# A change to a kernel

A Trainium2 kernel in Tile for eight cores. Each change is traced through the code before it is run; then its result is given, and at the end why.

## The inputs

From the reference program:

~~~python
kernel_name = 'mk_seq_preln_d1_jaxref_r8_ee266e'
~~~

The reference program's inputs, by name, type and shape, before any split over the cores:

~~~text
L0_attn_x: bfloat16 [16, 256, 256]
L0_attn_w_q_down: bfloat16 [192, 256]
L0_attn_q_norm_w: bfloat16 [192]
L0_attn_w_q_nope: bfloat16 [2048, 192]
L0_attn_w_q_rope: bfloat16 [1024, 192]
L0_attn_w_kv_down: bfloat16 [64, 256]
L0_attn_kv_norm_w: bfloat16 [64]
L0_attn_w_k_nope: bfloat16 [2048, 64]
L0_attn_w_v_up: bfloat16 [2048, 64]
L0_attn_w_k_rope: bfloat16 [64, 256]
L0_attn_w_o: bfloat16 [256, 2048]
L0_ffn_up_kernel: bfloat16 [256, 1024]
L0_ffn_up_bias: bfloat16 [1024]
L0_ffn_down_kernel: bfloat16 [1024, 256]
L0_ffn_down_bias: bfloat16 [256]
~~~

## The kernel

This version passes the check below.

~~~python
from contextlib import ExitStack
import numpy as np
import ml_dtypes
import concourse.bass as bass
import concourse.tile as tile
from concourse import mybir
from concourse.kernels.custom_comms.mesh import tile_mesh_allgather_device
from concourse.libnrt import PhysicalAddress, get_dma_mask_from_physical, logical_to_physical_core_id
ALL = ("core_a", "core_b", "hbm")
GROUPS = [list(range(8))]
F32 = mybir.dt.float32
BF = mybir.dt.bfloat16
I32 = mybir.dt.int32
U16 = mybir.dt.uint16
AF = mybir.ActivationFunctionType
OP = mybir.AluOpType
AX = mybir.AxisListType
SHIFT = 55.0
GELU = "gelu_apprx_tanh_and_others"
SCALE = 192.0 ** -0.5
def input_shard_spec():
    return {
        "L0_attn_x": (ALL, None, None),
        "L0_attn_w_v_up": (ALL, None),
        "L0_attn_w_o": (None, ALL),
        "L0_ffn_up_kernel": (None, ALL),
        "L0_ffn_down_kernel": (ALL, None),
    }
def _tables():
    inv = 1.0 / 10000.0 ** (np.arange(0, 64, 2, dtype=np.float32) / 64.0)
    fr = np.arange(256, dtype=np.float32)[:, None] * inv[None, :]
    cos, sin = np.cos(fr), np.sin(fr)
    q = np.stack([np.tile(cos.T, (4, 1)), np.tile(sin.T, (4, 1))], axis=1)
    k = np.stack([cos.reshape(2, 128, 32), sin.reshape(2, 128, 32)], axis=0)
    k = k.transpose(2, 1, 0, 3)
    k = np.ascontiguousarray(k).astype(np.float32).reshape(128, 128)
    first = np.concatenate([np.eye(128).astype(ml_dtypes.bfloat16).view(np.float32), k], axis=1)
    return np.ascontiguousarray(first), q.astype(ml_dtypes.bfloat16)
def kernel(tc, ins, outs):
    nc = tc.nc
    out = outs[0]
    x = ins["L0_attn_x"]
    cst_np, qtab_np = _tables()
    cst_d = nc.inline_tensor(cst_np, name="cst")
    qtab_d = nc.inline_tensor(qtab_np, name="qtab")
    with (
        tc.sbuf_pool(name="const", bufs=1) as cp,
        tc.sbuf_pool(name="work", bufs=2) as wk,
        ExitStack() as stack,
    ):
        early = ExitStack()
        banks = {}
        for name in ("o", "m0", "m1"):
            banks[name] = stack.enter_context(tc.psum_pool(name=f"ps_{name}", bufs=1))
        for name in ("s0", "s1", "s2", "s3"):
            banks[name] = early.enter_context(tc.psum_pool(name=f"ps_{name}", bufs=1))
        def C(shape, dt, name):
            return cp.tile(shape, dt, name=name)
        def bank(i, shape, dt, name):
            return banks[i].tile(shape, dt, name=name, tag="p")
        turn = [0]
        held = [None]
        def psm(shape, dt, name):
            turn[0] ^= 1
            return bank(held[0] or ("m1", "m0")[turn[0]], shape, dt, name)
        def pso(shape, dt, name):
            return bank("o", shape, dt, name)
        cst = C([128, 192], F32, "cst")
        ident = cst[:, 0:64].bitcast(BF)
        ktab = cst[:, 64:192].rearrange("p (t c d) -> p t c d", t=2, c=2)
        x_sb = C([128, 4, 256], BF, "x_sb")
        natq = C([96, 2, 256], BF, "natq")
        natk = C([128, 256], BF, "natk")
        wqp = C([128, 3104], BF, "wq")
        wq = wqp[:, 0:3072].rearrange("p (h e q) -> p h e q", h=8, e=2)
        wk_ = C([128, 8, 2, 64], BF, "wk_")
        wr = C([128, 8, 192], BF, "wr")
        qtab = C([128, 2, 256], BF, "qtab_sb")
        nw = C([128, 256], BF, "nw")
        upb = C([8, 128], BF, "upb")
        upw = C([128, 2, 128], BF, "upw")
        dnw = C([128, 256], BF, "dnw")
        wv = C([128, 2, 64], BF, "wv")
        wo = C([128, 2, 256], BF, "wo")
        dbias = C([128, 256], BF, "dbias")
        def row(name, n):
            return ins[name][:].rearrange("(a b) -> a b", a=1).broadcast_to([128, n])
        xr = x[:, :, :].rearrange("b (s p) h -> p (b s) h", p=128)
        nc.sync.dma_start(out=x_sb[:, 0:2, :], in_=xr[:, 0:2, :])
        nc.scalar.dma_start(out=cst[:], in_=cst_d[:, :])
        nc.sync.dma_start(out=natq[:], in_=ins["L0_attn_w_q_down"][:, :].rearrange("(a p) h -> p a h", p=96))
        nc.sync.dma_start(out=natk[0:64, :], in_=ins["L0_attn_w_kv_down"][:, :])
        nc.sync.dma_start(out=natk[64:128, :], in_=ins["L0_attn_w_k_rope"][:, :])
        nc.sync.dma_start(out=wr[:], in_=ins["L0_attn_w_q_rope"][:, :].rearrange("(r j) q -> r j q", j=8))
        nc.sync.dma_start(out=x_sb[:, 2:4, :], in_=xr[:, 2:4, :])
        nc.sync.dma_start(out=wq, in_=ins["L0_attn_w_q_nope"][:, :].rearrange("(h p e) q -> p h e q", p=128, e=2))
        nc.sync.dma_start(out=wk_[:], in_=ins["L0_attn_w_k_nope"][:, :].rearrange("(h p e) q -> p h e q", p=128, e=2))
        nc.gpsimd.dma_start(out=nw[:, 0:192], in_=row("L0_attn_q_norm_w", 192))
        nc.gpsimd.dma_start(out=nw[:, 192:256], in_=row("L0_attn_kv_norm_w", 64))
        nc.gpsimd.dma_start(out=dnw[:], in_=ins["L0_ffn_down_kernel"][:, :])
        nc.gpsimd.dma_start(out=upw[:], in_=ins["L0_ffn_up_kernel"][:, :].rearrange("(k p) f -> p k f", p=128))
        nc.sync.dma_start(out=qtab[:], in_=qtab_d[:, :, :])
        nc.sync.dma_start(out=wo[:], in_=ins["L0_attn_w_o"][:, :].rearrange("(k p) v -> p k v", p=128))
        nc.sync.dma_start(out=wv[:], in_=ins["L0_attn_w_v_up"][:, :].rearrange("(h v) l -> v h l", v=128))
        nc.sync.dma_start(out=upb[:], in_=ins["L0_ffn_up_bias"][:].rearrange("(a b) -> a b", a=8))
        nc.sync.dma_start(out=dbias[:], in_=row("L0_ffn_down_bias", 256))
        nshift = C([128, 1], F32, "nshift")
        eps5 = C([128, 1], F32, "eps5")
        eps6 = C([128, 1], F32, "eps6")
        nhalf = C([128, 4], F32, "nhalf")
        ones = C([128, 1], BF, "ones")
        kt_tok = C([128, 4, 129], BF, "kt_tok")
        st = C([128, 4, 6], F32, "st")
        mv = C([128, 4, 2], F32, "mv")
        rs1 = C([128, 4], F32, "rs1")
        xn = C([128, 4, 256], BF, "xn")
        xnT = C([128, 2, 512], BF, "xnT")
        cqT = C([96, 2, 512], BF, "cqT")
        Kp = C([128, 512], BF, "Kp")
        ss = C([128, 4, 2], F32, "ss")
        rr = C([128, 4, 2], F32, "rr")
        wT = C([128, 2, 320], BF, "wT")
        junk = C([128, 256], BF, "junk")
        R = C([96, 2, 2, 16, 4, 8], BF, "R")
        M = C([96, 2, 1024], BF, "M")
        vcol = C([128, 8], F32, "vcol")
        pack = C([128, 768], BF, "pack")
        pall = C([128, 8, 768], BF, "pall")
        heads, Qps, abs_, t1s, t3s = [], [], [], [], []
        for b in range(2):
            heads.append(C([128, 16, 256], BF, f"Qp{b}"))
            Qps.append(heads[b][:].rearrange("p (g h) q -> p h g q", h=4))
            abs_.append(C([128, 2, 4, 256], BF, f"ab{b}"))
            t1s.append(C([128, 4, 256], BF, f"t1{b}"))
            t3s.append(C([128, 4, 256], BF, f"t3{b}"))
        def rsqrt_cols(dst, src, n, eps):
            nc.vector.tensor_scalar(dst, src, eps, None, op0=OP.add)
            nc.gpsimd.tensor_tensor(dst, dst, nhalf[:, 0:n], op=OP.pow)
        def rsqrt_act(dst, src, n, eps):
            lt = wk.tile([128, n], F32, name="lt")
            nc.scalar.activation(lt[:], src, AF.Ln, bias=(eps5 if eps == 1e-5 else eps6)[:], scale=1.0)
            nc.scalar.activation(dst, lt[:], AF.Exp, scale=-0.5)
        def ln1_stats(b, parts=(0, 1)):
            for i in parts:
                t = 2 * b + i
                nc.vector.bn_stats(st[:, t, :], x_sb[:, t, :])
                nc.vector.bn_aggr(mv[:, t, :], st[:, t, :])
        def ln1_rsqrt(b):
            rsqrt_act(rs1[:, 2 * b:2 * b + 2], mv[:, 2 * b:2 * b + 2, 1], 2, 1e-5)
        def ln1_apply(b):
            for t in (2 * b, 2 * b + 1):
                nc.vector.tensor_scalar(xn[:, t, :], x_sb[:, t, :], mv[:, t, 0:1], rs1[:, t:t + 1], op0=OP.subtract, op1=OP.mult)
        def down_weights():
            for kk in range(2):
                p = bank(("s0", "s1")[kk], [128, 320], BF, "wTp")
                cs = slice(kk * 128, kk * 128 + 128)
                for a in range(2):
                    nc.tensor.transpose(p[:, a * 96:a * 96 + 96], natq[:, a, cs], ident[0:96, 0:96])
                nc.tensor.transpose(p[:, 192:320], natk[:, cs], ident)
                nc.scalar.copy(wT[:, kk, :], p[:])
        def x_transposed(b):
            p = bank("m0", [128, 2, 256], BF, "xnTp")
            for i in range(2):
                for kk in range(2):
                    nc.tensor.transpose(p[:, kk, i * 128:i * 128 + 128], xn[:, 2 * b + i, kk * 128:kk * 128 + 128], ident)
            nc.vector.tensor_copy(xnT[:, :, b * 256:b * 256 + 256], p[:])
        def proj_mm(b, bk):
            pr = pso([128, 2, 512], F32, "pr")
            prs = [pr[:, i, 0:256] for i in range(2)]
            pk = bank(bk, [128, 2, 64], F32, "prk")
            for i in range(2):
                t = 2 * b + i
                for kk in range(2):
                    nc.tensor.matmul(prs[i], lhsT=xnT[:, kk, t * 128:t * 128 + 128], rhs=wT[:, kk, 0:256], start=(kk == 0), stop=(kk == 1))
            for i in range(2):
                t = 2 * b + i
                for kk in range(2):
                    nc.tensor.matmul(pk[:, i, :], lhsT=xnT[:, kk, t * 128:t * 128 + 128], rhs=wT[:, kk, 256:320], start=(kk == 0), stop=(kk == 1))
            return prs, pk
        def proj_norm(b, prs):
            for i in range(2):
                t = 2 * b + i
                nc.scalar.activation(junk[:, 0:192], prs[i][:, 0:192], AF.Square, scale=192.0 ** -0.5, accum_out=ss[:, t, 0:1])
                nc.scalar.activation(junk[:, 192:256], prs[i][:, 192:256], AF.Square, scale=0.125, accum_out=ss[:, t, 1:2])
            s2 = ss[:, 2 * b:2 * b + 2, :].rearrange("p t c -> p (t c)")
            r2 = rr[:, 2 * b:2 * b + 2, :].rearrange("p t c -> p (t c)")
            rsqrt_act(r2, s2, 4, 1e-6)
        def rope_k(b, pk):
            m1 = wk.tile([128, 2, 2, 32], F32, name="m1")
            m2 = wk.tile([128, 2, 2, 32], F32, name="m2")
            for i in range(2):
                prk = pk[:, i, :].rearrange("p (a d) -> p a d", a=2)
                cosb = ktab[:, i, 0:1, :].broadcast_to([128, 2, 32])
                sinb = ktab[:, i, 1:2, :].broadcast_to([128, 2, 32])
                nc.vector.tensor_tensor(m1[:, i], prk, cosb, op=OP.mult)
                nc.vector.tensor_tensor(m2[:, i], prk, sinb, op=OP.mult)
            kk_ = kt_tok[:, 2 * b:2 * b + 2, :]
            nc.gpsimd.tensor_tensor(kk_[:, :, 0:32], m1[:, :, 0, :], m2[:, :, 1, :], op=OP.subtract)
            nc.gpsimd.tensor_tensor(kk_[:, :, 32:64], m1[:, :, 1, :], m2[:, :, 0, :], op=OP.add)
        cqs = [C([128, 192], BF, f"cq{t}") for t in range(4)]
        def latents_q(b, prs):
            for i in range(2):
                nc.vector.scalar_tensor_tensor(cqs[2 * b + i][:], prs[i][:, 0:192], rr[:, 2 * b + i, 0:1], nw[:, 0:192], op0=OP.mult, op1=OP.mult)
        def latents_qT(b, p2):
            for i in range(2):
                for c in range(2):
                    nc.tensor.transpose(p2[:, c, i * 128:i * 128 + 128], cqs[2 * b + i][:, c * 96:c * 96 + 96], ident)
            nc.vector.tensor_copy(cqT[:, :, b * 256:b * 256 + 256], p2[:])
        def latents_kv(b, prs):
            for i in range(2):
                t = 2 * b + i
                nc.vector.scalar_tensor_tensor(kt_tok[:, t, 64:128], prs[i][:, 192:256], rr[:, t, 1:2], nw[:, 192:256], op0=OP.mult, op1=OP.mult)
        def keys(b, p3):
            for i in range(2):
                nc.tensor.transpose(p3[:, i * 128:i * 128 + 128], kt_tok[:, 2 * b + i, 0:128], ident)
            nc.scalar.copy(Kp[:, b * 256:b * 256 + 256], p3[:])
        def rope_weights_mm(c, bk):
            pb = bank(bk, [96, 8, 128], BF, "pb")
            for j in range(8):
                nc.tensor.transpose(pb[:, j, :], wr[:, j, c * 96:c * 96 + 96], ident)
            return pb
        def rope_weights_out(c, a, pb, copy):
            sv = pb[:].rearrange("p j (h a d) -> p a h d j", h=16, a=2)
            copy(R[:, c, a], sv[:, a])
        def absorbed_weights(c, bk):
            pa = bk()
            for J in range(8):
                for e in range(2):
                    for h2 in range(2):
                        ps = slice(64 * h2, 64 * h2 + 64)
                        o = J * 384 + e * 192 + c * 96
                        nc.tensor.matmul(pa[h2][:, J * 64:J * 64 + 64], lhsT=wqp[ps, o:o + 128], rhs=wk_[ps, J, e, :], start=(e == 0), stop=(e == 1))
            Mv = M[:, c, :].rearrange("p (j h l) -> p j h l", j=8, h=2)
            for h2 in range(2):
                nc.scalar.copy(Mv[:, :, h2, :], pa[h2][0:96, :].rearrange("p (j l) -> p j l", j=8))
        def rope_mm(b, g, dst):
            bs = slice(b * 256, b * 256 + 256)
            for a in range(2):
                for c in range(2):
                    l = R[:, c, a, 4 * g:4 * g + 4].rearrange("p h d j -> p (h d j)")
                    nc.tensor.matmul(dst[:, a, :], lhsT=l, rhs=cqT[:, c, bs], start=(c == 0), stop=(c == 1))
            return dst
        def rope_out(b, g, dst):
            nc.scalar.copy(abs_[b][:, :, g, :], dst)
        def rope_rot(b, g2, eng=None, fast=False):
            gs = slice(2 * g2, 2 * g2 + 2)
            A, B = abs_[b][:, 0, gs, :], abs_[b][:, 1, gs, :]
            t1, t3 = t1s[b], t3s[b]
            cosb = qtab[:, 0:1, :].broadcast_to([128, 2, 256])
            sinb = qtab[:, 1:2, :].broadcast_to([128, 2, 256])
            t2 = wk.tile([128, 2, 256], BF, name="t2")
            t4 = wk.tile([128, 2, 256], BF, name="t4")
            Q = Qps[b]
            eng = eng or nc.vector
            def place(a, e, ta, tb, op):
                for h4 in range(4):
                    ps = slice(32 * h4, 32 * h4 + 32)
                    dst = Q[32 * a:32 * a + 32, h4, gs, :]
                    if h4 == 0:
                        e.tensor_tensor(ta[:, gs], ta[:, gs], tb[:], op=op)
                    (nc.gpsimd if fast and h4 % 2 else nc.sync).dma_start(out=dst, in_=ta[ps, gs])
            nc.vector.tensor_tensor(t1[:, gs], A, cosb, op=OP.mult)
            nc.vector.tensor_tensor(t2[:], B, sinb, op=OP.mult)
            place(0, nc.vector, t1, t2, OP.subtract)
            eng.tensor_tensor(t3[:, gs], B, cosb, op=OP.mult)
            eng.tensor_tensor(t4[:], A, sinb, op=OP.mult)
            place(1, eng, t3, t4, OP.add)
        def latent_mm(b, jj, dst):
            bs = slice(b * 256, b * 256 + 256)
            for j in range(2):
                J = jj * 2 + j
                for c in range(2):
                    nc.tensor.matmul(dst[:, j, :], lhsT=M[:, c, J * 128:J * 128 + 128], rhs=cqT[:, c, bs], start=(c == 0), stop=(c == 1))
            return dst
        def latent_out(b, jj, dst, copy):
            Q2 = Qps[b][:, :, jj, :].rearrange("p (j e) q -> p e j q", e=2)
            for e in range(2):
                copy(Q2[64:128, e], dst[64 * e:64 * e + 64])
        def latent_pair_out(b, p, dst, copy):
            Q2 = Qps[b][:, :, 2 * p:2 * p + 2, :].rearrange("p (j e) g q -> p e g j q", e=2)
            for e in range(2):
                copy(Q2[64:128, e], dst[64 * e:64 * e + 64])
        wt_ = C([128, 16, 32], BF, "wt_")
        wa = C([128, 16, 32], BF, "wa")
        qa = C([128, 16, 32], BF, "qa")
        hi = C([128, 512], BF, "hi")
        lo = C([128, 512], BF, "lo")
        lo2 = C([128, 512], BF, "lo2")
        g4 = C([128, 16, 32], BF, "g4")
        g5 = C([128, 4, 128], BF, "g5")
        sclb = C([128, 16], BF, "sclb")
        iscb = C([128, 16], BF, "iscb")
        g5f = g5[:].rearrange("p a b -> p (a b)").bitcast(U16)
        wtf = wt_[:].rearrange("p a b -> p (a b)").bitcast(U16)
        def quant_a():
            pq = bank("s0", [128, 4, 128], BF, "pq")
            for kk in range(2):
                nc.tensor.transpose(pq[:, 2 + kk, :], dnw[:, kk * 128:kk * 128 + 128], ident)
            for kk in range(2):
                nc.tensor.transpose(pq[:, kk, :], upw[:, kk, :], ident)
            nc.vector.tensor_copy(wt_[:].rearrange("p a b -> p (a b)"), pq[:].rearrange("p a b -> p (a b)"))
        amax = C([128, 16], F32, "amax")
        isc = C([128, 16], F32, "isc")
        p2e = C([128, 16], F32, "p2e")
        def quant_b():
            nc.vector.tensor_scalar(wa[:].rearrange("p a b -> p (a b)").bitcast(U16), wtf, 0x7FFF, None, op0=OP.bitwise_and)
            nc.vector.tensor_reduce(amax[:], wa[:], axis=AX.X, op=OP.max)
        def quant_b2():
            nc.vector.tensor_scalar(amax[:], amax[:], 1e-30, None, op0=OP.max)
            nc.vector.tensor_scalar(p2e[:].bitcast(I32), amax[:].bitcast(I32), 0x7F800000, None, op0=OP.bitwise_and)
            nc.vector.tensor_scalar(sclb[:], p2e[:], 0.25, None, op0=OP.mult)
            nc.vector.reciprocal(isc[:], sclb[:])
            nc.vector.tensor_copy(iscb[:], isc[:])
            nc.gpsimd.tensor_tensor(qa[:], wa[:], iscb[:].unsqueeze(2).broadcast_to([128, 16, 32]), op=OP.mult)
        def quant_c():
            qf = qa[:].rearrange("p a b -> p (a b)")
            nc.vector.tensor_scalar(lo[:], qf, 0.25, 0.5, op0=OP.is_ge, op1=OP.mult)
            nc.vector.tensor_scalar(lo2[:], qf, 0.75, 0.5, op0=OP.is_ge, op1=OP.mult)
            nc.vector.tensor_scalar(hi[:], qf, 1.0, None, op0=OP.max)
            nc.vector.tensor_scalar(hi[:].bitcast(U16), hi[:].bitcast(U16), 0x20, None, op0=OP.add)
            nc.vector.tensor_scalar(hi[:].bitcast(U16), hi[:].bitcast(U16), 0xFFC0, None, op0=OP.bitwise_and)
            nc.vector.tensor_scalar(hi[:], hi[:], 6.0, -1.0, op0=OP.min, op1=OP.add)
            nc.vector.tensor_scalar(g5f, wtf, 0x8000, None, op0=OP.bitwise_and)
            nc.gpsimd.tensor_tensor(lo[:], lo[:], lo2[:], op=OP.add)
            nc.gpsimd.tensor_tensor(hi[:], hi[:], lo[:], op=OP.add)
            nc.gpsimd.tensor_tensor(g4[:], hi[:].rearrange("p (a b) -> p a b", a=16), sclb[:].unsqueeze(2).broadcast_to([128, 16, 32]), op=OP.mult)
        def quant_sign():
            nc.vector.tensor_tensor(g5f, g5f, g4[:].rearrange("p a b -> p (a b)").bitcast(U16), op=OP.bitwise_or)
        def quant_d(pz):
            for kk in range(4):
                nc.tensor.transpose(pz[:, kk, :], g5[:, kk, :], ident)
            nc.vector.tensor_copy(pack[:, 0:512], pz[:].rearrange("p a b -> p (a b)"))
        woT = C([128, 2, 256], BF, "woT")
        def value_weights_a(pw):
            for h in range(2):
                for kk in range(2):
                    nc.tensor.transpose(pw[:, h, kk * 128:kk * 128 + 128], wo[:, kk, h * 128:h * 128 + 128], ident)
            nc.vector.tensor_copy(woT[:], pw[:])
        def value_weights_b(pn):
            nc.tensor.matmul(pn[0:64, :], lhsT=wv[:, 0, :], rhs=woT[:, 0, :], start=True, stop=True)
            nc.tensor.matmul(pn[64:128, :], lhsT=wv[:, 1, :], rhs=woT[:, 1, :], start=True, stop=True)
            nc.vector.tensor_copy(pack[:, 512:768], pn[:])
        def up_bias(vps):
            nc.tensor.transpose(vps[:], upb[:], ident[0:8, 0:8])
            nc.vector.tensor_copy(vcol[:], vps[:])
        warm = C([128, 512], BF, "warm")
        def keep_warm(n, bk="m1"):
            pwm = bank(bk, [128, 512], F32, "pwm")
            for _ in range(n):
                nc.tensor.matmul(pwm[:], lhsT=warm[:, 0:128], rhs=warm[:], start=True, stop=True)
        ET = mybir.EngineType
        stack.enter_context(tc.manual_schedule(engines={ET.PE, ET.Activation, ET.DVE, ET.Pool}))
        nc.scalar.preload_act_table_set("natural_log_exp_and_others")
        nc.vector.memset(warm[:], 0.0)
        nc.gpsimd.memset(ones[:], 1.0)
        nc.vector.memset(eps5[:], 1e-5)
        nc.vector.memset(eps6[:], 1e-6)
        nc.vector.memset(nshift[:], -SHIFT)
        nc.vector.memset(wqp[:, 3072:3104], 0.0)
        nc.gpsimd.memset(kt_tok[:, :, 128:129], 1.0)
        nc.gpsimd.memset(nhalf[:], -0.5)
        V = nc.vector.tensor_copy
        A = nc.scalar.copy
        HB = [128, 2, 256]
        keep_warm(5)
        ln1_stats(0)
        ln1_rsqrt(0)
        ln1_apply(0)
        down_weights()
        keep_warm(1)
        x_transposed(0)
        ln1_stats(1, (0,))
        pb0 = rope_weights_mm(0, "s2")
        prs0, pk0 = proj_mm(0, "s3")
        for a in range(2):
            rope_weights_out(0, a, pb0, V)
        ln1_stats(1, (1,))
        quant_a()
        pb1 = rope_weights_mm(1, "s1")
        proj_norm(0, prs0)
        for a in range(2):
            rope_weights_out(1, a, pb1, A)
        keep_warm(2)
        latents_q(0, prs0)
        latents_qT(0, bank("m0", [96, 2, 256], BF, "p2"))
        latents_kv(0, prs0)
        rope_k(0, pk0)
        ln1_rsqrt(1)
        r0 = rope_mm(0, 0, bank("s2", HB, F32, "pr2")[:])
        r1 = rope_mm(0, 1, bank("m1", HB, F32, "pr2")[:])
        rope_out(0, 0, r0)
        rope_out(0, 1, r1)
        def m_pair():
            t = pso([128, 2, 512], F32, "pa")
            return [t[:, 0], t[:, 1]]
        absorbed_weights(0, m_pair)
        quant_b()
        rope_rot(0, 0, fast=True)
        absorbed_weights(1, lambda: [bank(n, [128, 512], F32, "pa")[:] for n in ("s0", "s3")])
        keys(0, bank("s1", [128, 256], BF, "p3"))
        ln1_apply(1)
        value_weights_a(bank("m0", [128, 2, 256], BF, "pw"))
        r2 = rope_mm(0, 2, bank("s2", HB, F32, "pr2")[:])
        r3 = rope_mm(0, 3, bank("m1", HB, F32, "pr2")[:])
        l0 = latent_mm(0, 0, bank("s0", HB, F32, "pl")[:])
        l1 = latent_mm(0, 1, bank("s3", HB, F32, "pl")[:])
        latent_out(0, 0, l0, A)
        latent_out(0, 1, l1, A)
        rope_out(0, 2, r2)
        rope_out(0, 3, r3)
        x_transposed(1)
        quant_b2()
        prs1, pk1 = proj_mm(1, "m0")
        rope_k(1, pk1)
        rope_rot(0, 1, fast=True)
        early.close()
        ps_s_stack = ExitStack()
        ps_s = ps_s_stack.enter_context(tc.psum_pool(name="ps_s", bufs=2, reuse_waits="tile"))
        rl = C([128, 2, 4, 2, 4], F32, "rl")
        x2 = C([128, 4, 256], F32, "x2")
        xn2 = C([128, 4, 256], BF, "xn2")
        xn2T = C([128, 2, 512], BF, "xn2T")
        y = C([128, 4, 256], BF, "y")
        OT0 = C([128, 8, 256], BF, "OT0")
        OT1 = C([128, 8, 256], BF, "OT1")
        OTs = (OT0, OT1)
        Ps = {}
        Ons = {}
        def S(k, kt):
            b, g2, hp = k // 4, k % 4 // 2, k % 2
            if kt == 0:
                Ps[k] = wk.tile([128, 2, 2, 2, 256], BF, name="P", bufs=4)
            sc = ps_s.tile([128, 2, 512], F32, name="sc", tag="s")
            for i in range(2):
                nc.tensor.matmul(
                    sc[:, i, :].rearrange("p (g q) -> p g q", g=2), lhsT=Kp[:, b * 256 + kt * 128:b * 256 + kt * 128 + 128],
                    rhs=Qps[b][:, 2 * hp + i, 2 * g2:2 * g2 + 2, :],
                    start=True, stop=True,
                )
            nc.scalar.activation(Ps[k][:, kt].rearrange("p h g q -> p (h g q)"), sc[:].rearrange("p h q -> p (h q)"), AF.Exp, bias=nshift[:], scale=SCALE)
        def AV(k, alloc=None):
            b, P = k // 4, Ps[k]
            Ons[k] = wk.tile([128, 2, 4, 64], BF, name="On", bufs=3)
            o = (alloc or pso)([128, 2, 512], F32, "o")
            ov = o[:, :, 0:260].rearrange("p t (h l) -> p t h l", h=4)
            for qt in range(2):
                for gi in range(2):
                    for hi_ in range(2):
                        for kt in range(2):
                            nc.tensor.matmul(
                                ov[:, qt, 2 * gi + hi_, :], lhsT=P[:, kt, hi_, gi, qt * 128:qt * 128 + 128],
                                rhs=kt_tok[:, 2 * b + kt, 64:129], start=(kt == 0), stop=(kt == 1),
                            )
            r = rl[:, b, k % 4, :, :]
            nc.vector.reciprocal(r, ov[:, :, :, 64])
            nc.vector.tensor_tensor(Ons[k][:], ov[:, :, :, 0:64], r.unsqueeze(3).broadcast_to([128, 2, 4, 64]), op=OP.mult)
        def T(k, bk=None, copy=None):
            b, g2, hp = k // 4, k % 4 // 2, k % 2
            pt = bank(bk, [128, 2, 2, 128], BF, "pt") if bk else psm([128, 2, 2, 128], BF, "pt")
            for gi in range(2):
                for qt in range(2):
                    nc.tensor.transpose(pt[:, gi, qt, :], Ons[k][:, qt, 2 * gi:2 * gi + 2, :].rearrange("p h l -> p (h l)"), ident)
            OTv = OTs[b][:].rearrange("p (g h) q -> p g h q", h=2)
            (copy or nc.vector.tensor_copy)(OTv[:, 2 * g2:2 * g2 + 2, hp, :], pt[:].rearrange("p j a q -> p j (a q)"))
        st2 = C([128, 4, 6], F32, "st2")
        mv2 = C([128, 4, 2], F32, "mv2")
        rs2 = C([128, 4], F32, "rs2")
        def oproj_mm(po, b, qt, J, first, last):
            nc.tensor.matmul(po, lhsT=OTs[b][:, J, qt * 128:qt * 128 + 128], rhs=pall[:, J, 512:768], start=first, stop=last)
        def residual_mm(po, b):
            for qt in range(2):
                nc.tensor.matmul(po[:, qt, :], lhsT=ident, rhs=x_sb[:, 2 * b + qt, :], start=(qt == 0), stop=False)
        def oproj_group(po, k):
            g2, hp = k % 4 // 2, k % 2
            for qt in range(2):
                for gi in range(2):
                    oproj_mm(po[:, qt, :], k // 4, qt, 4 * g2 + 2 * gi + hp, False, k % 4 == 3 and gi == 1 and qt == 1)
        def ln2_stats(b, po, rsqrt=rsqrt_cols):
            for qt in range(2):
                nc.vector.bn_stats(st2[:, 2 * b + qt, :], po[:, qt, :])
            for t in (2 * b, 2 * b + 1):
                nc.vector.bn_aggr(mv2[:, t, :], st2[:, t, :])
            rsqrt(rs2[:, 2 * b:2 * b + 2], mv2[:, 2 * b:2 * b + 2, 1], 2, 1e-5)
        def ln2_apply(b, po):
            for qt in range(2):
                t = 2 * b + qt
                nc.vector.tensor_scalar(xn2[:, t, :], po[:, qt, :], mv2[:, t, 0:1], rs2[:, t:t + 1], op0=OP.subtract, op1=OP.mult)
        def residual(b, po):
            nc.vector.tensor_tensor(x2[:, 2 * b:2 * b + 2, :], po[:], dbias[:].unsqueeze(1).broadcast_to([128, 2, 256]), op=OP.add)
        def ln2_T(b, bk, copy=None):
            p = bank(bk, [128, 2, 256], BF, "xnTp2")
            for qt in range(2):
                for kk in range(2):
                    nc.tensor.transpose(p[:, kk, qt * 128:qt * 128 + 128], xn2[:, 2 * b + qt, kk * 128:kk * 128 + 128], ident)
            (copy or V)(xn2T[:, :, b * 256:b * 256 + 256], p[:])
        hTs = [C([128, 8, 256], BF, f"hT{b}") for b in range(2)]
        def up(b, f2, alloc):
            bs = slice(b * 256, b * 256 + 256)
            pu = alloc(HB, F32, "pu")
            for i in range(2):
                f = 2 * f2 + i
                for kk in range(2):
                    nc.tensor.matmul(pu[:, i, :], lhsT=pall[:, f, kk * 128:kk * 128 + 128], rhs=xn2T[:, kk, bs], start=(kk == 0), stop=(kk == 1))
            return pu
        def gelu(b, f2, pu):
            for i in range(2):
                f = 2 * f2 + i
                nc.scalar.activation(hTs[b][:, f, :], pu[:, i, :], AF.Gelu_apprx_tanh, bias=vcol[:, f:f + 1], scale=1.0)
        yalls = [C([128, 8, 256], BF, f"yall{t}") for t in range(4)]
        def finish(b, qt):
            t = 2 * b + qt
            nc.vector.tensor_tensor(yalls[t][:, 0, :], pds[b, qt][:], x2[:, t, :], op=OP.add)
        S(0, 0)
        proj_norm(1, prs1)
        S(0, 1)
        latents_q(1, prs1)
        latents_kv(1, prs1)
        S(1, 0)
        l2 = latent_mm(0, 2, bank("m1", HB, F32, "pl")[:])
        l3 = latent_mm(0, 3, bank("m0", HB, F32, "pl")[:])
        latent_out(0, 2, l2, A)
        latent_out(0, 3, l3, A)
        latents_qT(1, pso([96, 2, 256], BF, "p2"))
        S(1, 1)
        r01 = pso([128, 2, 2, 256], F32, "pr2")
        for i in range(2):
            rope_mm(1, i, r01[:, i])
        quant_c()
        value_weights_b(bank("m0", [128, 256], F32, "pn"))
        nc.vector.tensor_copy(abs_[1][:, :, 0:2, :].rearrange("p a g q -> p g a q"), r01[:])
        S(2, 0)
        r2 = rope_mm(1, 2, bank("m1", HB, F32, "pr2")[:])
        r3 = rope_mm(1, 3, bank("m0", HB, F32, "pr2")[:])
        rope_out(1, 2, r2)
        quant_sign()
        S(2, 1)
        quant_d(pso([128, 4, 128], BF, "pz"))
        rope_out(1, 3, r3)
        rope_rot(1, 0, fast=True)
        S(3, 0)
        l0 = latent_mm(1, 0, bank("m1", HB, F32, "pl")[:])
        AV(0)
        l1 = latent_mm(1, 1, bank("m0", HB, F32, "pl")[:])
        latent_out(1, 0, l0, A)
        latent_out(1, 1, l1, A)
        keys(1, bank("m1", [128, 256], BF, "p3"))
        S(3, 1)
        rope_rot(1, 1, fast=True)
        tile_mesh_allgather_device(tc, pall[:], pack[:], "R p f -> S p R f", replica_groups=GROUPS)
        AV(1)
        l2 = latent_mm(1, 2, bank("m0", HB, F32, "pl")[:])
        S(4, 0)
        T(0, "m1")
        latent_out(1, 2, l2, V)
        S(4, 1)
        l3 = latent_mm(1, 3, bank("m1", HB, F32, "pl")[:])
        latent_out(1, 3, l3, A)
        AV(2)
        S(5, 0)
        T(1, "m0")
        S(5, 1)
        AV(3)
        S(6, 0)
        AV(4)
        S(6, 1)
        T(2, "m1")
        up_bias(bank("m0", [128, 8], BF, "vps"))
        S(7, 0)
        T(3, "m1")
        AV(5)
        S(7, 1)
        po0 = bank("m0", HB, F32, "po")
        residual_mm(po0, 0)
        oproj_group(po0, 0)
        T(4, "m1")
        AV(6)
        oproj_group(po0, 1)
        AV(7, lambda shape, dt, name: ps_s.tile(shape, dt, name=name, tag="s"))
        oproj_group(po0, 2)
        oproj_group(po0, 3)
        ps_s_stack.close()
        for name in ("s0", "s1", "s2", "s3"):
            banks[name] = stack.enter_context(tc.psum_pool(name=f"ps_{name}b", bufs=1, reuse_waits="tile"))
        T(5, "m1", A)
        T(6, "s0", A)
        po1 = bank("s2", HB, F32, "po")
        residual_mm(po1, 1)
        oproj_group(po1, 4)
        ok0 = C([128, 64], BF, "ok0")
        ok = C([128, 64], BF, "ok")
        okp = C([128, 1], BF, "okp")
        flag = C([1, 1], I32, "flag")
        rlf = rl[:].rearrange("p a b c d -> p (a b c d)")
        nc.gpsimd.tensor_scalar(ok0[:], rlf, 1e-36, None, op0=OP.is_ge)
        ln2_stats(0, po0, rsqrt_act)
        T(7, "s1", A)
        nc.scalar.preload_act_table_set(GELU)
        oproj_group(po1, 5)
        nc.vector.scalar_tensor_tensor(ok[:], rlf, 1e28, ok0[:], op0=OP.is_le, op1=OP.mult)
        nc.vector.tensor_reduce(okp[:], ok[:], axis=AX.X, op=OP.min)
        ln2_apply(0, po0)
        oproj_group(po1, 6)
        pf = bank("m1", [1, 1], F32, "pf")
        nc.tensor.matmul(pf[:], lhsT=okp[:], rhs=ones[:], start=True, stop=True)
        nc.vector.tensor_scalar(flag[:], pf[:], 127.5, None, op0=OP.is_lt)
        ln2_T(0, "s3")
        oproj_group(po1, 7)
        ln2_stats(1, po1)
        unsafe = nc.values_load(flag[0:1, 0:1], min_val=0, max_val=1, skip_runtime_bounds_check_because="a comparison's result is 0 or 1")
        with tc.If(unsafe != 0, preferred_fallthrough_block=False):
            pox = [po0, po1]
            for b in range(2):
                for qt in range(2):
                    nc.tensor.matmul(pox[b][:, qt, :], lhsT=ident, rhs=warm[:, 0:256], start=(qt == 0), stop=False)
            with tc.For_i(0, 8, 1) as J:
                for b in range(2):
                    Ox = wk.tile([128, 2, 2, 64], BF, name="Ox")
                    for e in range(2):
                        sc = pso([128, 2, 512], F32, "sx")[:, 0, :].rearrange("p (t q) -> p t q", t=2)
                        mx = wk.tile([128, 2], F32, name="mx")
                        dn = wk.tile([128, 2], F32, name="dn")
                        Px = wk.tile([128, 2, 256], BF, name="Px")
                        q = heads[b][:, bass.ds(J * 2 + e, 1), :].rearrange("p a q -> p (a q)")
                        for qt in range(2):
                            nc.tensor.matmul(sc[:, qt, :], lhsT=q[:, qt * 128:qt * 128 + 128], rhs=Kp[:, b * 256:b * 256 + 256], start=True, stop=True)
                        nc.vector.tensor_reduce(mx[:], sc, axis=AX.X, op=OP.max)
                        nc.vector.tensor_scalar(mx[:], mx[:], -SCALE, None, op0=OP.mult)
                        for qt in range(2):
                            nc.scalar.activation(Px[:, qt, :], sc[:, qt, :], AF.Exp, bias=mx[:, qt:qt + 1], scale=SCALE, accum_out=dn[:, qt:qt + 1])
                        nc.vector.reciprocal(dn[:], dn[:])
                        PxT = wk.tile([128, 2, 256], BF, name="PxT")
                        px = bank("s0", [128, 2, 256], BF, "px")
                        for qt in range(2):
                            for kt in range(2):
                                nc.tensor.transpose(px[:, kt, qt * 128:qt * 128 + 128], Px[:, qt, kt * 128:kt * 128 + 128], ident)
                        nc.vector.tensor_copy(PxT[:], px[:])
                        ox = bank("s1", [128, 2, 64], F32, "ox")
                        for qt in range(2):
                            for kt in range(2):
                                nc.tensor.matmul(ox[:, qt, :], lhsT=PxT[:, kt, qt * 128:qt * 128 + 128], rhs=kt_tok[:, 2 * b + kt, 64:128], start=(kt == 0), stop=(kt == 1))
                        nc.vector.tensor_tensor(Ox[:, :, e, :], ox[:], dn[:].unsqueeze(2).broadcast_to([128, 2, 64]), op=OP.mult)
                    OTx = wk.tile([128, 256], BF, name="OTx")
                    px = bank("s0", [128, 256], BF, "px")
                    for qt in range(2):
                        nc.tensor.transpose(px[:, qt * 128:qt * 128 + 128], Ox[:, qt].rearrange("p e l -> p (e l)"), ident)
                    nc.vector.tensor_copy(OTx[:], px[:])
                    for qt in range(2):
                        nc.tensor.matmul(pox[b][:, qt, :], lhsT=OTx[:, qt * 128:qt * 128 + 128], rhs=pall[:, bass.ds(J, 1), 512:768].rearrange("p a v -> p (a v)"), start=False, stop=False)
            for b in range(2):
                for qt in range(2):
                    nc.tensor.matmul(pox[b][:, qt, :], lhsT=ident, rhs=x_sb[:, 2 * b + qt, :], start=False, stop=(qt == 1))
            for b in range(2):
                ln2_stats(b, pox[b], rsqrt_act)
            ln2_apply(0, pox[0])
            ln2_T(0, "s3", A)
            nc.scalar.preload_act_table_set(GELU)
        ln2_apply(1, po1)
        pds = {}
        def down(b, qt, fs, bk=None):
            if bk:
                pds[b, qt] = bank(bk, [128, 256], F32, "pd")
            for f in fs:
                nc.tensor.matmul(pds[b, qt][:], lhsT=hTs[b][:, f, qt * 128:qt * 128 + 128], rhs=pall[:, f, 256:512], start=(f == 0), stop=(f == 7))
        def up_gelu(b, f2, bk):
            gelu(b, f2, up(b, f2, lambda *a: bank(bk, *a)))
        for f2 in range(4):
            up_gelu(0, f2, ("m1", "s3", "s0", "s1")[f2])
        down(0, 0, range(4), "m1")
        ln2_T(1, "o")
        residual(0, po0)
        residual(1, po1)
        down(0, 1, range(4), "s3")
        up_gelu(1, 0, "s0")
        down(0, 0, range(4, 8))
        up_gelu(1, 1, "s1")
        up_gelu(1, 2, "s2")
        down(0, 1, range(4, 8))
        up_gelu(1, 3, "m0")
        for qt in range(2):
            finish(0, qt)
        for qt in range(2):
            down(1, qt, range(8), ("o", "m1")[qt])
            finish(1, qt)
        shared = [yl[:, 1:8] for yl in yalls]
        with tc.collective(replica_groups=GROUPS, shared_outs=shared, sems=4) as tcc:
            for arm in tc.SwitchCoreId([ET.Pool, ET.SP], n=128):
                rank = arm.logical % 8
                home = arm.logical - rank
                def phys(r):
                    return logical_to_physical_core_id(home + r, arm.node_id_4, trn_type="TRN2")
                root = phys(0)
                if rank == 0:
                    tcc.wait_entry_barrier(synchronizes=shared)
                for t, yl in enumerate(yalls):
                    b, qt = t // 2, t % 2
                    if rank:
                        pa = PhysicalAddress.from_phys(root, node_id=arm.node_id_4)
                        tcc.remote_dma(
                            yl[:, rank], yl[:, 0], remote_sem=tcc.sems[t], pid=pa.pnc, routing_id=pa.rid,
                            dma_engine_mask=get_dma_mask_from_physical(arm.pa.phys, root),
                        )
                    else:
                        total = sum(bin(get_dma_mask_from_physical(phys(r), root)).count("1") for r in range(1, 8))
                        tcc.wait_inc(tcc.sems[t], total, acquire=[yl[:, 1:8]])
                        nc.sync.dma_start(out=out[b::2, qt * 128:qt * 128 + 128, :].rearrange("r p h -> p r h"), in_=yl[:])
~~~

## The check

Each version is built for the chip and then run in the instruction-level simulator with its race detector on. The run must end, and the outputs must be finite and agree with the reference within bounds. A version can fail by a data race, a semaphore race, a deadlock, NaN or inf, wrong values, a read of memory that it has not written, or a refusal by the build. The simulator fills memory that was never written with NaN and refuses most reads of bytes that still belong to an earlier tile. Tile gives a tile its slot at its first write; tiles of one tag take their slots in the order in which the code first writes them, while other ready work may be reordered; a deadlock over slots is found when the kernel is built.

## Change 1, to the kernel above

~~~diff
--- before.py
+++ after.py
@@ -222,17 +222,18 @@
         def rope_weights_out(c, a, pb, copy):
             sv = pb[:].rearrange("p j (h a d) -> p a h d j", h=16, a=2)
             copy(R[:, c, a], sv[:, a])
-        def absorbed_weights(c, bk):
-            pa = bk()
-            for J in range(8):
+        def absorbed_mm(c, hf, dst):
+            pv = dst.rearrange("p (h j l) -> p h j l", h=2, j=4)
+            for j in range(4):
+                J = 4 * hf + j
                 for e in range(2):
                     for h2 in range(2):
                         ps = slice(64 * h2, 64 * h2 + 64)
                         o = J * 384 + e * 192 + c * 96
-                        nc.tensor.matmul(pa[h2][:, J * 64:J * 64 + 64], lhsT=wqp[ps, o:o + 128], rhs=wk_[ps, J, e, :], start=(e == 0), stop=(e == 1))
-            Mv = M[:, c, :].rearrange("p (j h l) -> p j h l", j=8, h=2)
-            for h2 in range(2):
-                nc.scalar.copy(Mv[:, :, h2, :], pa[h2][0:96, :].rearrange("p (j l) -> p j l", j=8))
+                        nc.tensor.matmul(pv[:, h2, j, :], lhsT=wqp[ps, o:o + 128], rhs=wk_[ps, J, e, :], start=(e == 0), stop=(e == 1))
+        def absorbed_out(c, hf, dst, copy):
+            Mv = M[:, c, hf * 512:hf * 512 + 512].rearrange("p (j h l) -> p h j l", j=4, h=2)
+            copy(Mv, dst[0:96, :].rearrange("p (h j l) -> p h j l", h=2, j=4))
         def rope_mm(b, g, dst):
             bs = slice(b * 256, b * 256 + 256)
             for a in range(2):
@@ -240,8 +241,8 @@
                     l = R[:, c, a, 4 * g:4 * g + 4].rearrange("p h d j -> p (h d j)")
                     nc.tensor.matmul(dst[:, a, :], lhsT=l, rhs=cqT[:, c, bs], start=(c == 0), stop=(c == 1))
             return dst
-        def rope_out(b, g, dst):
-            nc.scalar.copy(abs_[b][:, :, g, :], dst)
+        def rope_out(b, g, dst, copy=None):
+            (copy or nc.scalar.copy)(abs_[b][:, :, g, :], dst)
         def rope_rot(b, g2, eng=None, fast=False):
             gs = slice(2 * g2, 2 * g2 + 2)
             A, B = abs_[b][:, 0, gs, :], abs_[b][:, 1, gs, :]
@@ -390,29 +391,30 @@
         r1 = rope_mm(0, 1, bank("m1", HB, F32, "pr2")[:])
         rope_out(0, 0, r0)
         rope_out(0, 1, r1)
-        def m_pair():
-            t = pso([128, 2, 512], F32, "pa")
-            return [t[:, 0], t[:, 1]]
-        absorbed_weights(0, m_pair)
+        pm = [bank(n, [128, 512], F32, "pa")[:] for n in ("s0", "s3")]
+        for c in range(2):
+            absorbed_mm(c, 0, pm[c])
+        for c in range(2):
+            absorbed_out(c, 0, pm[c], A)
         quant_b()
         rope_rot(0, 0, fast=True)
-        absorbed_weights(1, lambda: [bank(n, [128, 512], F32, "pa")[:] for n in ("s0", "s3")])
+        po2 = pso([128, 2, 512], F32, "pa")
+        for c in range(2):
+            absorbed_mm(c, 1, po2[:, c])
         keys(0, bank("s1", [128, 256], BF, "p3"))
-        ln1_apply(1)
-        value_weights_a(bank("m0", [128, 2, 256], BF, "pw"))
         r2 = rope_mm(0, 2, bank("s2", HB, F32, "pr2")[:])
+        l0 = latent_mm(0, 0, bank("m0", HB, F32, "pl")[:])
+        l1 = latent_mm(0, 1, bank("s3", HB, F32, "pl")[:])
         r3 = rope_mm(0, 3, bank("m1", HB, F32, "pr2")[:])
-        l0 = latent_mm(0, 0, bank("s0", HB, F32, "pl")[:])
-        l1 = latent_mm(0, 1, bank("s3", HB, F32, "pl")[:])
         latent_out(0, 0, l0, A)
         latent_out(0, 1, l1, A)
-        rope_out(0, 2, r2)
-        rope_out(0, 3, r3)
-        x_transposed(1)
-        quant_b2()
-        prs1, pk1 = proj_mm(1, "m0")
-        rope_k(1, pk1)
-        rope_rot(0, 1, fast=True)
+        for c in range(2):
+            absorbed_out(c, 1, po2[:, c], A)
+        rope_out(0, 2, r2, V)
+        rope_out(0, 3, r3, V)
+        rope_rot(0, 1, nc.gpsimd, fast=True)
+        value_weights_a(bank("m0", [128, 2, 256], BF, "pw"))
+        ln1_apply(1)
         early.close()
         ps_s_stack = ExitStack()
         ps_s = ps_s_stack.enter_context(tc.psum_pool(name="ps_s", bufs=2, reuse_waits="tile"))
@@ -511,8 +513,12 @@
             t = 2 * b + qt
             nc.vector.tensor_tensor(yalls[t][:, 0, :], pds[b, qt][:], x2[:, t, :], op=OP.add)
         S(0, 0)
+        S(0, 1)
+        x_transposed(1)
+        quant_b2()
+        prs1, pk1 = proj_mm(1, "m0")
+        rope_k(1, pk1)
         proj_norm(1, prs1)
-        S(0, 1)
         latents_q(1, prs1)
         latents_kv(1, prs1)
         S(1, 0)
@@ -561,14 +567,14 @@
         S(5, 1)
         AV(3)
         S(6, 0)
+        S(6, 1)
         AV(4)
-        S(6, 1)
+        S(7, 0)
         T(2, "m1")
         up_bias(bank("m0", [128, 8], BF, "vps"))
-        S(7, 0)
+        S(7, 1)
+        AV(5)
         T(3, "m1")
-        AV(5)
-        S(7, 1)
         po0 = bank("m0", HB, F32, "po")
         residual_mm(po0, 0)
         oproj_group(po0, 0)
~~~

### Trace

1. The diff, in order.
- `absorbed_weights` becomes `absorbed_mm(c, hf, dst)` plus `absorbed_out`. One 2 KiB bank (512 fp32) holds both `h2` halves for four J, where each `h2` had its own bank before.
- `rope_out` takes a `copy`.
- Schedule: `pm` in banks s0 and s3, `po2` in the two banks of "o". `keys(0)` keeps s1, `l0` moves to m0, `l1` stays in s3. `rope_out(0,2)` and `(0,3)` go to VectorE. `rope_rot(0,1)` uses GpSimd for t3/t4. `value_weights_a` and `ln1_apply(1)` move later.
- `x_transposed(1)`, `quant_b2`, `proj_mm(1)` and `rope_k(1)` move after `S(0,0)` and `S(0,1)`.
- The tail swaps `S(6,1)`, `S(7,0)`, `S(7,1)` with `AV(4)`, `AV(5)`, `T(2)`, `T(3)`.

2. Indices of `absorbed_mm`. For hf=0, j=0: J=0, and at c=0, e=0 `o` is 0. For hf=0, j=3, c=1, e=1: o = 1152+192+96 = 1440. For hf=1, j=3: J=7 and o = 2688+192+96 = 2976, so `o:o + 128` ends at 3104, the width of `wqp`, whose last 32 columns the memset writes. `pv` splits 512 as 2·4·64, which matches. The output is 128 partitions by 64 columns. Addresses close.

3. `absorbed_out`. `M[:, c, hf*512:hf*512+512]` split as `(j h l)` puts J, h2 at J·128+h2·64, the layout that `Mv` had with j=8. The source is read as `(h j l)`, as it was written. Both operands are [96, 2, 4, 64]. ScalarE may read PSUM and write bf16 to SBUF. This closes.

4. Does each start flag stay harmless now that both `h2` halves share a bank? The line is `nc.tensor.matmul(pv[:, h2, j, :], ..., start=(e == 0), stop=(e == 1))` inside `for e` and then `for h2`. Trip c=0, hf=0, j=0, bank s0:
- e=0, h2=0: start clears the bank's bits, then writes columns 0–63 and sets their bits.
- e=0, h2=1: start clears the whole bank's bits on the quadrants written, all four, then writes columns 256–319. The bits of columns 0–63 are now clear.
- e=1, h2=0: no start. The bits of columns 0–63 are clear, so it overwrites, and the e=0 product is lost.
- e=1, h2=1: the bits of 256–319 are set, so it adds correctly.

The Trainium skill's PSUM page says that a `first_mm` clears the bits of the full 2 KiB bank on the written quadrants, and that a later matmul without it overwrites where the bit is clear. The middle trip, j=2, does the same to columns 128–191; the last, hf=1, j=3, to 192–255. Every h2=0 block of M would hold only its e=1 term. The old code kept each `h2` in its own bank with e=0 and e=1 adjacent there, so nothing fell between them. This is a definite value fault.

5. Is there also an access conflict? `ps = slice(64 * h2, 64 * h2 + 64)` takes partitions 0–63 for h2=0 and 64–127 for h2=1, for both `wqp` and `wk_`. These are two row tiles of the array. Successive matmuls alternate between them: (e0,h0), (e0,h1), (e1,h0), (e1,h1). All write partitions 0–127 of one bank.

The TensorE page of the Trainium skill says that matmuls from distinct row groups run concurrently, starting about 4 ns apart. Its PSUM page says that different row tiles may not access one bank at the same time, that software must synchronise them, and that two such writes into one bank × quadrant raise a collision. Does anything order them? Both are on PE and write one tile, so they get queue order only, and queue order is not enough across row tiles. No wait stands between the lines. In the old code `pa[h2]` chose bank 0 or 1 of `pso`, or s0 against s3, so simultaneous row tiles met different banks. Here the same bank meets both in every trip: s0 for c=0, s3 for c=1, then each bank of `po2`. That is an unordered PSUM bank conflict, first met at the second matmul of the first call.

6. Slots around the new calls under program order. `pm` on s0 follows `pq`, copied by VectorE in `quant_a`; on s3 it follows `pk0`, read by `rope_k(0)`. `po2` follows `prs0`, last read by `latents_kv(0)`. `l0` on m0 follows `p2`, copied earlier. `l1` on s3 follows `pm[1]`, read by `absorbed_out(1,0)`. `r3` on m1 follows `r1`, read by `rope_out(0,1)`. Every releasing read is issued before, on an engine that does not wait for the new tile, so no cycle forms.

7. Producers of moved reads. `latent_mm(0,0)` and `(0,1)` read M columns 0–511, written by `absorbed_out(c,0)`. `latent_mm(0,2)` reads from 512, after `absorbed_out(c,1)`. `S(0,0)` needs `rope_rot(0,0)` and the jj=0,1 latents, all earlier. `rope_rot(0,1)` on GpSimd touches `abs_`, `qtab`, `t3s` and `t4`, all SBUF, so the rule against GpSimd in PSUM is kept. VectorE `rope_out` has one PSUM input, which is legal.

8. After `S(0,1)`: `x_transposed(1)` reuses m0 after `pw`, `proj_mm(1)` reuses "o" after `po2`, and `pk1` takes m0 after VectorE copies `xnTp`. `l2` on m1 waits for `rope_out(0,3)`; `l3` on m0 waits for `rope_k(1)`. Each is issued earlier.

9. Tail counts. P has four slots: `S(7,0)` writes P7 after `AV(3)` frees P3. On has three: `AV(5)` writes On5 after `T(2)` frees On2, with On3 and On4 live; `AV(6)` needs On3, freed by `T(3)` before it. No deadlock.

10. Weighing. Two faults sit in one loop. The row-tile conflict would arise during simulation at the first `absorbed_mm(0, 0, ...)`, with nothing between the two writes. The lost e=0 terms are certain as well. With the race detector running, the conflict should be met first. A pass is very unlikely.

Verdict before the run: it fails with a data race (chance of passing: 3 in 100).

### Result

The version failed with a data race.

~~~text
concourse.bass_interp.WorkerRaceCondition: Worker process crashed during simulation: 1 (exit code 1), 2 (exit code 1), 3 (exit code 1), 4 (exit code 1), 5 (exit code 1), 6 (exit code 1), 7 (exit code 1), 8 (exit code 1)
Worker 1 raised bass_rust.PsumBankConflict: PSUM bank conflict (core 0): PE WRITE(pa_332) and the earlier PE WRITE(pa_332) both use PSUM bank 4, partitions 0-31, and nothing orders them: the earlier instruction is PE instruction #118 and engine PE is only synchronized with PE instructions through #100. PSUM collision: two Tensor Engine matmuls from different row tiles (stationary operands at SBUF partitions 0 and 64, tiling mode 64x128) write the same PSUM bank quadrant (partitions 0-127 and 0-127) without ordering. The PE array runs different row tiles of one tiling mode concurrently; on trn2 [cut]
Prior Instruction I-334 :  PE Matmult wait:S[DMAHW0_88]>=32 out=[dt.float32@pa_332_set:[[512, 128], [1, 64]]] in=[dt.bfloat16@wk__126_set:[[1024, 64], [1, 64]], dt.bfloat16@wq_125_set:[[3104, 64], [1, 128]]] start_tensor_calc=True stop_tensor_calc=False tile_size=(64, 128) tile_position=(0, 0) ldweights=False  layer=timed_kernel
Current Instruction I-335 :  PE Matmult out=[dt.float32@pa_332_set+256:[[512, 128], [1, 64]]] in=[dt.bfloat16@wk__126_set+65536:[[1024, 64], [1, 64]], dt.bfloat16@wq_125_set+198656:[[3104, 64], [1, 128]]] start_tensor_calc=True stop_tensor_calc=False tile_size=(64, 128) tile_position=(64, 0) ldweights=False  layer=timed_kernel
Prior Instruction Traceback:
File "kernel.py", line 396, in kernel
absorbed_mm(c, 0, pm[c])
File "kernel.py", line 233, in absorbed_mm
nc.tensor.matmul(pv[:, h2, j, :], lhsT=wqp[ps, o:o + 128], rhs=wk_[ps, J, e, :], start=(e == 0), stop=(e == 1))
~~~

## Trying a fix

Step 5 found this fault: instructions I-334 and I-335, from SBUF partitions 0 and 64 in mode 64x128, write columns 0 and 256 of pa_332 in bank 4. Step 4's lost e=0 terms share its cause. A bank per `h2`, shared by both `c`, cures both and keeps the split by J.

~~~diff
--- before.py
+++ after.py
@@ -224,5 +224,5 @@
             copy(R[:, c, a], sv[:, a])
         def absorbed_mm(c, hf, dst):
-            pv = dst.rearrange("p (h j l) -> p h j l", h=2, j=4)
+            pv = [d.rearrange("p (c j l) -> p c j l", c=2, j=4) for d in dst]
             for j in range(4):
                 J = 4 * hf + j
@@ -231,8 +231,8 @@
                         ps = slice(64 * h2, 64 * h2 + 64)
                         o = J * 384 + e * 192 + c * 96
-                        nc.tensor.matmul(pv[:, h2, j, :], lhsT=wqp[ps, o:o + 128], rhs=wk_[ps, J, e, :], start=(e == 0), stop=(e == 1))
-        def absorbed_out(c, hf, dst, copy):
-            Mv = M[:, c, hf * 512:hf * 512 + 512].rearrange("p (j h l) -> p h j l", j=4, h=2)
-            copy(Mv, dst[0:96, :].rearrange("p (h j l) -> p h j l", h=2, j=4))
+                        nc.tensor.matmul(pv[h2][:, c, j, :], lhsT=wqp[ps, o:o + 128], rhs=wk_[ps, J, e, :], start=(e == 0), stop=(e == 1))
+        def absorbed_out(h2, hf, dst, copy):
+            Mv = M[:, :, hf * 512:hf * 512 + 512].rearrange("p c (j h l) -> p h c j l", j=4, h=2)
+            copy(Mv[:, h2], dst[0:96, :].rearrange("p (c j l) -> p c j l", c=2, j=4))
         def rope_mm(b, g, dst):
             bs = slice(b * 256, b * 256 + 256)
@@ -394,12 +394,12 @@
         pm = [bank(n, [128, 512], F32, "pa")[:] for n in ("s0", "s3")]
         for c in range(2):
-            absorbed_mm(c, 0, pm[c])
-        for c in range(2):
-            absorbed_out(c, 0, pm[c], A)
+            absorbed_mm(c, 0, pm)
+        for h2 in range(2):
+            absorbed_out(h2, 0, pm[h2], A)
         quant_b()
         rope_rot(0, 0, fast=True)
         po2 = pso([128, 2, 512], F32, "pa")
         for c in range(2):
-            absorbed_mm(c, 1, po2[:, c])
+            absorbed_mm(c, 1, [po2[:, 0], po2[:, 1]])
         keys(0, bank("s1", [128, 256], BF, "p3"))
         r2 = rope_mm(0, 2, bank("s2", HB, F32, "pr2")[:])
@@ -409,6 +409,6 @@
         latent_out(0, 0, l0, A)
         latent_out(0, 1, l1, A)
-        for c in range(2):
-            absorbed_out(c, 1, po2[:, c], A)
+        for h2 in range(2):
+            absorbed_out(h2, 1, po2[:, h2], A)
         rope_out(0, 2, r2, V)
         rope_out(0, 3, r3, V)
~~~

Each bank now meets one row tile only. Within a bank, e=1 directly follows its e=0, so a later start clears only bits of finished columns. Two `c` by four J by 64 columns fill exactly 512. Each copy reads and writes [96, 2, 4, 64], and both copies of a half precede the latents that need it. The new strides and the moved schedule, which this run never reached, are the remaining risks; the slot orders close. Chance of passing: 88 in 100.

The patched version passed the check.

The pass bears out the shared bank as the fault, and the new strides with the moved schedule; no run tested a hunk alone, and the patched version was not run on a chip. It cures the fault. "Each bank now meets one row tile only" holds only within `absorbed_mm`: s3, which takes the h2=1 matmuls from partition 64, also takes the 128-partition matmuls of `pk0`, whose operands start at partition 0. Given up: copying the c=0 bank while the c=1 matmuls run.

## Why change 1 failed

The deciding rule is in the message and in the Trainium skill's PSUM page: different row tiles of one tiling mode run concurrently and may not write one bank and quadrant unordered. Disjoint columns do not help. Before the change `pa[h2]` protected these lines.

A chip would be harmed: the same page measured error 1004 for such writes at four or more columns per matmul, and here each writes 64.

The trace in hindsight. The forecast was right. Step 5 decided it, naming the pair, the bank s0 and the missing order; the message confirms tile positions (0, 0) and (64, 0).

Step 4's lost e=0 terms follow from the skill's zero-region rule but were not seen, since the race stopped the simulation. The slot and tail checks of steps 6 to 9 agree with the pass of the patched version, which keeps that schedule. One reason in step 6, "on an engine that does not wait for the new tile", is too wide: ScalarE frees s3 in `absorbed_out(1,0)` and later waits for `l1` in that bank. No cycle forms there because the freeing read is issued first.

To carry over. When a change merges PSUM tiles, check each pair of matmuls of one tiling mode that no wait separates, neighbouring or not: do they use different row tiles (operands that start at different partitions) while their outputs share a bank and quadrant? Queue order and disjoint columns do not separate them.
